# Semaphore baselines and store tracking reworked across the record scatter, edge aggregation, attention maxima and per-tile node passes

A Trainium2 kernel in raw Bass, reviewed for correctness before it was run.

## The reference

~~~python
import numpy as np
import jax
import jax.numpy as jnp
def _softmax(x, axis=-1):
    return jax.nn.softmax(x, axis=axis)
def _gelu(x):
    return jax.nn.gelu(x, approximate=True)
def _silu(x):
    return jax.nn.silu(x)
def _sigmoid(x):
    return jax.nn.sigmoid(x)
def _layernorm(x, axis=-1, eps=1e-05):
    m = jnp.mean(x, axis=axis, keepdims=True)
    v = jnp.var(x, axis=axis, keepdims=True)
    return (x - m) / jnp.sqrt(v + eps)
def _scatter_add(tgt, idx, src, axis=0):
    return tgt.at[idx].add(src)
def _segment_sum(src, seg, n):
    return jax.ops.segment_sum(src, seg, n)
kernel_name = 'mk_gnn_resnorm_d4_gnn_r16_6ef9b5'
def setup_inputs(seed: int=0):
    np.random.seed(seed)
    _w = jnp.asarray
    def _rec_inputs():
        import jax
        import jax.numpy as jnp
        _gk = jax.random.key(seed)
        x = -6.415e-05 + 1 * jax.random.normal(jax.random.fold_in(_gk, 1), (3125, 512), jnp.float32)
        src = jax.random.randint(jax.random.fold_in(_gk, 2), (50000,), 0, 3125, jnp.int32)
        dst = jnp.minimum((3125 * jax.random.uniform(jax.random.fold_in(_gk, 3), (50000,)) ** 2.0).astype(jnp.int32), 49999)
        _o = jnp.argsort(dst, stable=True)
        src = src[_o]
        dst = dst[_o]
        edge_attr_4 = 0.000126197 + 0.999763 * jax.random.normal(jax.random.fold_in(_gk, 11), (50000, 4), jnp.float32)
        edge_weight = jax.random.uniform(jax.random.fold_in(_gk, 13), (50000,), jnp.float32, 0.0, 0.999998)
        return (x, src, dst, edge_attr_4, edge_weight)
    x, src, dst, edge_attr_4, edge_weight = _rec_inputs()
    def _L0_gnn_setup():
        import jax, jax.numpy as jnp
        import numpy as np
        N = 1250
        E = 20000
        IN = 512
        H = 4
        C = 128
        ED = 4
        NEG_SLOPE = 0.2
        BN_EPS = 1e-05
        def _edge_gat(x, edge_index, edge_attr, W, W_edge, att_src, att_dst, att_edge, bias, gamma, beta):
            n = x.shape[0]
            loop = jnp.arange(n, dtype=edge_index.dtype)
            src = jnp.concatenate([edge_index[0], loop])
            dst = jnp.concatenate([edge_index[1], loop])
            ea = jnp.concatenate([edge_attr, jnp.broadcast_to(edge_attr.mean(0), (n, edge_attr.shape[1]))], 0)
            h = (x @ W).reshape(n, H, C)
            a_src = (h * att_src[None]).sum(-1)
            a_dst = (h * att_dst[None]).sum(-1)
            e = (ea @ W_edge).reshape(-1, H, C)
            a_edge = (e * att_edge[None]).sum(-1)
            alpha = a_src[src] + a_dst[dst] + a_edge
            alpha = jax.nn.leaky_relu(alpha, NEG_SLOPE)
            amax = jax.lax.stop_gradient(jax.ops.segment_max(alpha, dst, num_segments=n))
            ex = jnp.exp(alpha - amax[dst])
            denom = jax.ops.segment_sum(ex, dst, num_segments=n)
            att = ex / (denom[dst] + 1e-16)
            msg = h[src] * att[:, :, None]
            out = jax.ops.segment_sum(msg, dst, num_segments=n).reshape(n, H * C) + bias
            mu = out.mean(0)
            var = out.var(0)
            return (out - mu) / jnp.sqrt(var + BN_EPS) * gamma + beta
        key = jax.random.key(seed)
        ks = jax.random.split(key, 10)
        x = jax.random.normal(ks[0], (N, IN), dtype=jnp.float32)
        edge_index = jax.random.randint(ks[1], (2, E), 0, N, dtype=jnp.int64)
        edge_attr = jax.random.normal(ks[2], (E, ED), dtype=jnp.float32)
        W = jax.random.normal(ks[3], (IN, H * C), dtype=jnp.float32) / np.sqrt(IN)
        W_edge = jax.random.normal(ks[4], (ED, H * C), dtype=jnp.float32) / np.sqrt(ED)
        att_src = jax.random.normal(ks[5], (H, C), dtype=jnp.float32) / np.sqrt(C)
        att_dst = jax.random.normal(ks[6], (H, C), dtype=jnp.float32) / np.sqrt(C)
        att_edge = jax.random.normal(ks[7], (H, C), dtype=jnp.float32) / np.sqrt(C)
        bias = jnp.zeros((H * C,), dtype=jnp.float32)
        gamma = jnp.ones((H * C,), dtype=jnp.float32)
        beta = jnp.zeros((H * C,), dtype=jnp.float32)
        return {'x': x, 'edge_index': edge_index, 'edge_attr': edge_attr, 'W': W, 'W_edge': W_edge, 'att_src': att_src, 'att_dst': att_dst, 'att_edge': att_edge, 'bias': bias, 'gamma': gamma, 'beta': beta}
    _L0_gnn_all = _L0_gnn_setup()
    _L0_gnn_in = {k: v for k, v in _L0_gnn_all.items() if k in ('W', 'W_edge', 'att_src', 'att_dst', 'att_edge', 'bias', 'gamma', 'beta')}
    del _L0_gnn_all
    def _L1_gnn_setup():
        import jax, jax.numpy as jnp
        import numpy as np
        EPS = 1e-12
        def _gcn_conv(x, W, b, src, dst, w, n_nodes):
            h = x @ W
            deg = jax.ops.segment_sum(w, dst, num_segments=n_nodes)
            dinv = jnp.where(deg > 0, jax.lax.rsqrt(deg), 0.0)
            norm = dinv[src] * w * dinv[dst]
            out = jax.ops.segment_sum(h[src] * norm[:, None], dst, num_segments=n_nodes)
            return out + b
        key = jax.random.key(seed)
        ks = jax.random.split(key, 6)
        N, E, F_in, F_hid, F_out = (3125, 25000, 512, 256, 512)
        node_features = jax.random.normal(ks[0], (N, F_in), dtype=jnp.float32)
        node_features = node_features / jnp.linalg.norm(node_features, axis=-1, keepdims=True)
        edge_index = jax.random.randint(ks[1], (2, E), 0, N, dtype=jnp.int64)
        edge_weight = jax.random.uniform(ks[2], (E,), dtype=jnp.float32)
        W1 = jax.random.normal(ks[3], (F_in, F_hid), dtype=jnp.float32) / np.sqrt(F_in)
        b1 = jnp.zeros((F_hid,), dtype=jnp.float32)
        W2 = jax.random.normal(ks[4], (F_hid, F_out), dtype=jnp.float32) / np.sqrt(F_hid)
        b2 = jnp.zeros((F_out,), dtype=jnp.float32)
        return {'node_features': node_features, 'edge_index': edge_index, 'edge_weight': edge_weight, 'W1': W1, 'b1': b1, 'W2': W2, 'b2': b2}
    _L1_gnn_all = _L1_gnn_setup()
    _L1_gnn_in = {k: v for k, v in _L1_gnn_all.items() if k in ('W1', 'b1', 'W2', 'b2')}
    del _L1_gnn_all
    def _L2_gnn_setup():
        import jax, jax.numpy as jnp
        import numpy as np
        key = jax.random.key(seed)
        ks = jax.random.split(key, 8)
        n_nodes, n_edges, in_dim, out_dim = (3125, 25000, 512, 512)
        x = jax.random.normal(ks[0], (n_nodes, in_dim), dtype=jnp.float32)
        edge_index = jax.random.randint(ks[1], (2, n_edges), 0, n_nodes, dtype=jnp.int64)
        edge_weight = jax.random.uniform(ks[2], (n_edges,), dtype=jnp.float32)
        s = 1.0 / np.sqrt(in_dim)
        W_self = jax.random.uniform(ks[3], (out_dim, in_dim), minval=-s, maxval=s, dtype=jnp.float32)
        b_self = jax.random.uniform(ks[4], (out_dim,), minval=-s, maxval=s, dtype=jnp.float32)
        W_neigh = jax.random.uniform(ks[5], (out_dim, in_dim), minval=-s, maxval=s, dtype=jnp.float32)
        b_neigh = jax.random.uniform(ks[6], (out_dim,), minval=-s, maxval=s, dtype=jnp.float32)
        return {'x': x, 'edge_index': edge_index, 'edge_weight': edge_weight, 'W_self': W_self, 'b_self': b_self, 'W_neigh': W_neigh, 'b_neigh': b_neigh}
    _L2_gnn_all = _L2_gnn_setup()
    _L2_gnn_in = {k: v for k, v in _L2_gnn_all.items() if k in ('W_self', 'b_self', 'W_neigh', 'b_neigh')}
    del _L2_gnn_all
    def _L3_gnn_setup():
        import jax, jax.numpy as jnp
        import numpy as np
        N_NODES = 3125
        N_EDGES = 100000
        IN_F = 512
        OUT_F = 512
        key = jax.random.key(seed)
        k1, k2, k3, k4, k5 = jax.random.split(key, 5)
        input = jax.random.normal(k1, (N_NODES, IN_F), dtype=jnp.float32)
        edge_index = jax.random.randint(k2, (2, N_EDGES), 0, N_NODES, dtype=jnp.int64)
        edge_vals = jax.random.uniform(k3, (N_EDGES,), dtype=jnp.float32)
        stdv = 1.0 / np.sqrt(OUT_F)
        weight = jax.random.uniform(k4, (IN_F, OUT_F), dtype=jnp.float32, minval=-stdv, maxval=stdv)
        bias = jax.random.uniform(k5, (OUT_F,), dtype=jnp.float32, minval=-stdv, maxval=stdv)
        return {'input': input, 'edge_index': edge_index, 'edge_vals': edge_vals, 'weight': weight, 'bias': bias}
    _L3_gnn_all = _L3_gnn_setup()
    _L3_gnn_in = {k: v for k, v in _L3_gnn_all.items() if k in ('weight', 'bias')}
    del _L3_gnn_all
    return {'x': x, 'src': src, 'dst': dst, 'edge_attr_4': edge_attr_4, 'edge_weight': edge_weight, 'L0_gnn_W': _L0_gnn_in['W'], 'L0_gnn_W_edge': _L0_gnn_in['W_edge'], 'L0_gnn_att_src': _L0_gnn_in['att_src'], 'L0_gnn_att_dst': _L0_gnn_in['att_dst'], 'L0_gnn_att_edge': _L0_gnn_in['att_edge'], 'L0_gnn_bias': _L0_gnn_in['bias'], 'L0_gnn_gamma': _L0_gnn_in['gamma'], 'L0_gnn_beta': _L0_gnn_in['beta'], 'L1_gnn_W1': _L1_gnn_in['W1'], 'L1_gnn_b1': _L1_gnn_in['b1'], 'L1_gnn_W2': _L1_gnn_in['W2'], 'L1_gnn_b2': _L1_gnn_in['b2'], 'L2_gnn_W_self': _L2_gnn_in['W_self'], 'L2_gnn_b_self': _L2_gnn_in['b_self'], 'L2_gnn_W_neigh': _L2_gnn_in['W_neigh'], 'L2_gnn_b_neigh': _L2_gnn_in['b_neigh'], 'L3_gnn_weight': _L3_gnn_in['weight'], 'L3_gnn_bias': _L3_gnn_in['bias']}
def reference(x, src, dst, edge_attr_4, edge_weight, L0_gnn_W, L0_gnn_W_edge, L0_gnn_att_src, L0_gnn_att_dst, L0_gnn_att_edge, L0_gnn_bias, L0_gnn_gamma, L0_gnn_beta, L1_gnn_W1, L1_gnn_b1, L1_gnn_W2, L1_gnn_b2, L2_gnn_W_self, L2_gnn_b_self, L2_gnn_W_neigh, L2_gnn_b_neigh, L3_gnn_weight, L3_gnn_bias):
    import jax
    import jax.numpy as jnp
    def _L0_gnn_ref(x, edge_index, edge_attr, W, W_edge, att_src, att_dst, att_edge, bias, gamma, beta):
        import jax, jax.numpy as jnp
        import numpy as np
        N = 1250
        E = 20000
        IN = 512
        H = 4
        C = 128
        ED = 4
        NEG_SLOPE = 0.2
        BN_EPS = 1e-05
        def _edge_gat(x, edge_index, edge_attr, W, W_edge, att_src, att_dst, att_edge, bias, gamma, beta):
            n = x.shape[0]
            loop = jnp.arange(n, dtype=edge_index.dtype)
            src = jnp.concatenate([edge_index[0], loop])
            dst = jnp.concatenate([edge_index[1], loop])
            ea = jnp.concatenate([edge_attr, jnp.broadcast_to(edge_attr.mean(0), (n, edge_attr.shape[1]))], 0)
            h = (x @ W).reshape(n, H, C)
            a_src = (h * att_src[None]).sum(-1)
            a_dst = (h * att_dst[None]).sum(-1)
            e = (ea @ W_edge).reshape(-1, H, C)
            a_edge = (e * att_edge[None]).sum(-1)
            alpha = a_src[src] + a_dst[dst] + a_edge
            alpha = jax.nn.leaky_relu(alpha, NEG_SLOPE)
            amax = jax.lax.stop_gradient(jax.ops.segment_max(alpha, dst, num_segments=n))
            ex = jnp.exp(alpha - amax[dst])
            denom = jax.ops.segment_sum(ex, dst, num_segments=n)
            att = ex / (denom[dst] + 1e-16)
            msg = h[src] * att[:, :, None]
            out = jax.ops.segment_sum(msg, dst, num_segments=n).reshape(n, H * C) + bias
            mu = out.mean(0)
            var = out.var(0)
            return (out - mu) / jnp.sqrt(var + BN_EPS) * gamma + beta
        return _edge_gat(x, edge_index, edge_attr, W, W_edge, att_src, att_dst, att_edge, bias, gamma, beta)
    def _L1_gnn_ref(node_features, edge_index, edge_weight, W1, b1, W2, b2):
        import jax, jax.numpy as jnp
        import numpy as np
        EPS = 1e-12
        def _gcn_conv(x, W, b, src, dst, w, n_nodes):
            h = x @ W
            deg = jax.ops.segment_sum(w, dst, num_segments=n_nodes)
            dinv = jnp.where(deg > 0, jax.lax.rsqrt(deg), 0.0)
            norm = dinv[src] * w * dinv[dst]
            out = jax.ops.segment_sum(h[src] * norm[:, None], dst, num_segments=n_nodes)
            return out + b
        N = node_features.shape[0]
        loop = jnp.arange(N, dtype=edge_index.dtype)
        src = jnp.concatenate([edge_index[0], loop])
        dst = jnp.concatenate([edge_index[1], loop])
        w = jnp.concatenate([edge_weight, jnp.ones((N,), dtype=edge_weight.dtype)])
        x = _gcn_conv(node_features, W1, b1, src, dst, w, N)
        x = jax.nn.relu(x)
        x = _gcn_conv(x, W2, b2, src, dst, w, N)
        nrm = jnp.linalg.norm(x, axis=-1, keepdims=True)
        return x / jnp.maximum(nrm, EPS)
    def _L2_gnn_ref(x, edge_index, edge_weight, W_self, b_self, W_neigh, b_neigh):
        import jax, jax.numpy as jnp
        import numpy as np
        n_nodes = x.shape[0]
        row, col = (edge_index[0], edge_index[1])
        msg = x[row] * edge_weight[:, None]
        x_neigh = jax.ops.segment_sum(msg, col, num_segments=n_nodes)
        degree = jax.ops.segment_sum(edge_weight, col, num_segments=n_nodes)
        degree = jnp.maximum(degree, 1.0)
        x_neigh = x_neigh / degree[:, None]
        x_self = x @ W_self.T + b_self
        x_neigh = x_neigh @ W_neigh.T + b_neigh
        return x_self + x_neigh
    def _L3_gnn_ref(input, edge_index, edge_vals, weight, bias):
        import jax, jax.numpy as jnp
        import numpy as np
        N_NODES = 3125
        N_EDGES = 100000
        IN_F = 512
        OUT_F = 512
        support = jnp.matmul(input, weight)
        dst, src = (edge_index[0], edge_index[1])
        messages = support[src] * edge_vals[:, None]
        output = jax.ops.segment_sum(messages, dst, num_segments=input.shape[0])
        return output + bias
    edge_index = jnp.stack([src, dst])
    x = _layernorm(x + _L0_gnn_ref(x, edge_index, edge_attr_4, L0_gnn_W, L0_gnn_W_edge, L0_gnn_att_src, L0_gnn_att_dst, L0_gnn_att_edge, L0_gnn_bias, L0_gnn_gamma, L0_gnn_beta), axis=-1)
    x = _layernorm(x + _L1_gnn_ref(x, edge_index, edge_weight, L1_gnn_W1, L1_gnn_b1, L1_gnn_W2, L1_gnn_b2), axis=-1)
    x = _layernorm(x + _L2_gnn_ref(x, edge_index, edge_weight, L2_gnn_W_self, L2_gnn_b_self, L2_gnn_W_neigh, L2_gnn_b_neigh), axis=-1)
    x = _layernorm(x + _L3_gnn_ref(x, edge_index, edge_weight, L3_gnn_weight, L3_gnn_bias), axis=-1)
    return x
_drawn_inputs = setup_inputs
def setup_inputs(seed=0):
    import zlib
    import numpy as np
    out = dict(_drawn_inputs(seed))
    spreads = {'L0_gnn_bias': (0.0, 0.8),
     'L0_gnn_gamma': (1.0, 0.2),
     'L0_gnn_beta': (0.0, 0.1),
     'L1_gnn_b1': (0.0, 0.1),
     'L1_gnn_b2': (0.0, 0.1)}
    factors = {'L3_gnn_bias': 4.457}
    for name, (base, spread) in spreads.items():
        noise = np.random.default_rng([zlib.crc32(name.encode()), seed]).standard_normal(out[name].shape)
        drawn = base * np.exp(spread * noise) if base else spread * noise
        out[name] = jnp.asarray(drawn.astype(out[name].dtype))
    for name, factor in factors.items():
        out[name] = (out[name] * factor).astype(out[name].dtype)
    return out
~~~

## The kernel before

This version passed the check below.

Parts that the change does not touch are left out, as marked.

~~~python
from contextlib import ExitStack
import concourse.bass as bass
from concourse import mybir
FP = mybir.dt.float32
I32 = mybir.dt.int32
BF = mybir.dt.bfloat16
ALU = mybir.AluOpType
ACT = mybir.ActivationFunctionType
AX = mybir.AxisListType
P = 128
N_NODES, F, HEADS, N_EDGES, HID = 3125, 512, 4, 50000, 256
C = F // HEADS
NT = -(-N_NODES // P)
NODES_PAD = NT * P
LAST_ROWS = N_NODES - (NT - 1) * P
BT = 8
EC = -(-N_EDGES // (P * BT)) * BT
EDGES_PAD = P * EC
TILES_USED = (N_EDGES + NT * (P - 1)) // P
TILES = -(-TILES_USED // (2 * BT)) * 2 * BT
TILES_PAD = TILES + BT
TC = TILES_PAD + -(-(EDGES_PAD - N_EDGES) // P)
REC = 8
R_LOCAL, R_OTHER, R_W, R_EA = 0, 1, 2, 4
NEG_SLOPE, EPS_BN, EPS_LN, EPS_DEN, EPS_NORM = 0.2, 1e-5, 1e-5, 1e-16, 1e-12
MASKED = -1e30
ACCW = F + BT
DEN, DEG = F, F + HEADS
TINY = 1e-30
# ... lines 30 to 66 left out
class Scope:
# ... lines 68 to 76 left out
    def sb(self, name, shape, dt=FP):
        return self.ctx.enter_context(self.nc.sbuf_tensor(f"{self.name}_{name}", shape, dt))
    def ps(self, name, shape):
        return self.ctx.enter_context(self.nc.psum_tensor(f"{self.name}_{name}", shape, FP))
    def sem(self, name):
        self.sems.append(self.nc.alloc_semaphore(f"{self.name}_{name}"))
# ... lines 83 to 113 left out
def place(nc, k, name, key_dram, slots, buckets, records, other_dram):
    with Scope(nc, name) as s:
# ... lines 116 to 123 left out
        p_cnt = s.ps("p_cnt", [P, 2 * NT])
        loaded, own, counted, summed = s.sem("loaded"), s.sem("own"), s.sem("counted"), s.sem("summed")
        with nc.Block() as block:
            @block.sync
# ... lines 128 to 131 left out
            def _(pe):
                pe.wait_ge(counted, 1)
                pe.matmul(p_cnt[:, 0:NT], k.before[:, :], cnt[:, :], start=True, stop=True)
                pe.matmul(p_cnt[:, NT:2 * NT], k.ones[:, :], cnt[:, :], start=True, stop=True).then_inc(summed, 1)
            @block.vector
            def _(dve):
# ... lines 138 to 152 left out
                dve.tensor_tensor(cnt[:, :], ends[:, 1:NT + 1], ends[:, 0:NT], ALU.subtract).then_inc(counted, 1)
                dve.wait_ge(summed, 1)
                c.run(dve.tensor_scalar(tiles_i[:, :], p_cnt[:, NT:2 * NT], float(P - 1), None, ALU.add))
                c.run(dve.tensor_scalar(tiles_i[:, :], tiles_i[:, :], 7, None, ALU.arith_shift_right))
# ... lines 157 to 177 left out
def scatter_records(nc, name, records, slots, table, blank):
    with Scope(nc, name) as s:
        rec = s.sb("rec", [P, 2, BT, REC])
        row = s.sb("row", [P, 2, BT], I32)
        blanked, staged = s.sem("blanked"), s.sem("staged")
        written = [s.sem(f"written{h}") for h in range(2)]
        issued = s.sem("issued")
        batches = EC // BT
        with nc.Block() as block:
            @block.sync
            def _(sp):
                sp.dma_start(table.rearrange("(l t) f -> l (t f)", l=P), blank[:, :]).then_inc(blanked, 16)
            @block.scalar
            def _(act):
                def stage(g, h):
                    act.wait_ge(written[h], (g - h) * (BT * 16 // 2))
                    act.copy(row[:, h, :], col(slots, g * BT, BT))
                    act.copy(rec[:, h, :, :], col(records, g * BT, BT)).then_inc(staged, 1)
                with act.Fori(0, (batches - 1) // 2) as i:
                    g = i * 2
                    stage(g, 0)
                    stage(g + 1, 1)
                stage(batches - 1, 0)
            @block.gpsimd
            def _(pool):
                pool.wait_ge(blanked, 16)
                def scatter(g, h):
                    pool.wait_ge(staged, g + 1)
                    pool.sem_inc(issued, 1)
                    for n in range(BT):
                        pool.indirect_dma_start(
                            table, bass.IndirectOffsetOnAxis(row[:, h, n:n + 1], 0),
                            rec[:, h, n, :], None).then_inc(written[h], 16)
                with pool.Fori(0, (batches - 1) // 2) as i:
                    g = i * 2
                    scatter(g, 0)
                    scatter(g + 1, 1)
                scatter(batches - 1, 0)
                pool.wait_ge(written[0], (batches + 1) // 2 * BT * 16)
                pool.wait_ge(written[1], batches // 2 * BT * 16)
def load_records(nc, name, table, rec):
    with Scope(nc, name) as s:
# ... lines 220 to 226 left out
def aggregate(nc, k, name, rec, buckets, table, width, acc, clear):
    RING, AHEAD = 4, 2
    with Scope(nc, name) as s:
        rows = s.sb("rows", [P, BT, width])
        index = s.sb("index", [P, 2, BT], I32)
        hot = s.sb("hot", [P, RING, P])
        part = [s.ps(f"part{i}", [P, F]) for i in range(RING)]
        gathered = [s.sem(f"gathered{n}") for n in range(BT)]
        indexed, granted, hot_ready = s.sem("indexed"), s.sem("granted"), s.sem("hot_ready")
        summed, added, cleared = s.sem("summed"), s.sem("added"), s.sem("cleared")
        other = rec[:, :, R_OTHER].bitcast(I32)
        with nc.Block() as block:
            @block.scalar
            def _(act):
                with act.Fori(0, TILES // BT // 2) as i:
                    g = i * 2
                    for h in range(2):
                        act.wait_ge(summed, g * BT + BT * h)
                        act.copy(index[:, h, :], col(other, g * BT + BT * h, BT)).then_inc(indexed, 1)
            @block.gpsimd
            def _(pool):
                with pool.Fori(0, TILES // BT // 2) as i:
                    g = i * 2
                    for h in range(2):
                        pool.wait_ge(indexed, g + (h + 1))
                        for n in range(BT):
                            pool.wait_ge(summed, g * BT + (h * BT + n + 1))
                            pool.sem_inc(granted, 1)
                            pool.indirect_dma_start(
                                rows[:, n, :], None, table,
                                bass.IndirectOffsetOnAxis(index[:, h, n:n + 1], 0)).then_inc(gathered[n], 16)
            @block.vector
            def _(dve):
                def weigh(j, n):
                    dve.tensor_scalar(hot[:, n % RING, :], k.columns[:, 0:P], col(rec[:, :, R_LOCAL], j),
                                      col(rec[:, :, R_W], j), ALU.is_equal, ALU.mult).then_inc(hot_ready, 1)
                if clear:
                    dve.memset(acc[:, :, 0:width], 0.0).then_inc(cleared, 1)
                    dve.wait_ge(cleared, 1)
                for n in range(AHEAD):
                    weigh(n, n)
                with dve.Fori(0, TILES // BT // 2) as i:
                    g = i * 2
                    for h in range(2):
                        tile = bucket_registers(nc, mybir.EngineType.DVE, buckets, g * BT + h * BT)
                        for n in range(BT):
                            u = h * BT + n
                            dve.wait_ge(summed, g * BT + (u + AHEAD - RING + BT + 1))
                            weigh(g * BT + (u + AHEAD), u + AHEAD)
                            dve.wait_ge(summed, g * BT + (u + BT + 1))
                            dve.wait_ge(added, g * BT + (u + RING))
                            here = acc[:, bass.ds(tile[n], 1), 0:width]
                            dve.tensor_tensor(here, here, part[n % RING][:, 0:width].unsqueeze(1),
                                              ALU.add).then_inc(added, 1)
            @block.tensor
            def _(pe):
                pe.sem_inc(summed, BT)
                pe.sem_inc(added, RING)
                with pe.Fori(0, TILES // BT // 2) as i:
                    g = i * 2
                    for u in range(2 * BT):
                        pe.wait_ge(hot_ready, g * BT + (u + 1))
                        pe.wait_ge(gathered[u % BT], g * 16 + (u // BT + 1) * 16)
                        pe.wait_ge(added, g * BT + (u + 1))
                        pe.matmul(part[u % RING][:, 0:width], hot[:, u % RING, :], rows[:, u % BT, :],
                                  start=True, stop=True).then_inc(summed, 1)
def setup(nc, k, inp, w, blank):
    with Scope(nc, "set") as s:
        w0 = s.sb("w0", [P, F // P, F])
# ... lines 296 to 300 left out
        p_ea = s.ps("p_ea", [P, 4])
        loaded, own, counted, summed = s.sem("loaded"), s.sem("own"), s.sem("counted"), s.sem("summed")
        with nc.Block() as block:
            @block.sync
# ... lines 305 to 312 left out
            def _(pe):
                pe.wait_ge(counted, 1)
                pe.matmul(p_ea[:, :], k.ones[:, :], ea_sum[:, :], start=True, stop=True).then_inc(summed, 1)
            @block.vector
            def _(dve):
# ... lines 318 to 333 left out
                c.run(dve.tensor_reduce(w.v_edge[:, :, :], prod[:, :, :].rearrange(
                    "p a (h c) -> p a h c", h=HEADS), AX.X, ALU.add))
                dve.wait_ge(summed, 1)
                c.run(dve.tensor_scalar(mean_ea[:, :], p_ea[:, :], 1.0 / N_EDGES, None, ALU.mult))
                c.run(dve.tensor_tensor(tmp[:, :, :], w.v_edge[:, :, :].rearrange("p a h -> p h a"),
                                        mean_ea[:, :].unsqueeze(1).broadcast_to([P, HEADS, 4]), ALU.mult))
                c.run(dve.tensor_reduce(w.mean_logit[:, :], tmp[:, :, :], AX.X, ALU.add))
def node_pass(nc, k, s, kt, constants, weights, banks, loads, stores, prepare, n_prepare, finish,
              n_finish, act_steps):
    s.a_t = s.sb("a_t", [P, 2, kt * P])
    p_t = [s.ps(f"p_t{i}", [P, kt * P]) for i in range(2)]
    constant = s.sem("constant")
    loaded = [s.sem(f"loaded{q}") for q in range(4)]
    stored = [s.sem(f"stored{q}") for q in range(2)]
    prepared, turned, copied, multiplied = (s.sem(n) for n in ("prepared", "turned", "copied", "multiplied"))
    finished, own_p, own_f = s.sem("finished"), s.sem("own_p"), s.sem("own_f")
    asked, answered = s.sem("asked"), s.sem("answered")
    n_loads, n_stores = len(loads(0, 0)), len(stores(0, 0))
    n_steps = len(act_steps)
    with nc.Block() as block:
        @block.sync
        def _(sp):
            for to, of in constants:
                sp.dma_start(to, of).then_inc(constant, 16)
            def load(t, q):
                sp.wait_ge(finished, t + 1)
                for to, of in loads(t, q):
                    sp.dma_start(to, of).then_inc(loaded[q], 16)
            if n_loads:
                with sp.Fori(0, (NT - 1) // 4) as i:
                    t = i * 4
                    for q in range(4):
# ... lines 366 to 368 left out
        def _(dve):
            dve.wait_ge(constant, 16 * len(constants))
            def first(t, q):
                if n_loads:
                    dve.wait_ge(loaded[q], uses4(t, q, 16 * n_loads))
                if prepare is None:
                    dve.sem_inc(prepared, 1)
                    return
                dve.wait_ge(turned, t + 1)
                c = Chain(dve, own_p, t * n_prepare)
                prepare(dve, c, t, q).then_inc(prepared, 1)
                assert c.n == n_prepare
            def second(t, q):
                dve.wait_ge(multiplied, t + 3)
                dve.wait_ge(stored[q % 2], (t - q % 2) * (8 * n_stores))
                def through_act(i, instruction):
                    instruction.then_inc(asked, 1)
                    dve.wait_ge(answered, t * n_steps + (i + 1))
                c = Chain(dve, own_f, t * n_finish)
                finish(dve, c, through_act, t, q).then_inc(finished, 1)
                assert c.n == n_finish
            tiles_ahead(dve, first, second)
        @block.tensor
        def _(pe):
            pe.sem_inc(turned, 2)
            pe.sem_inc(copied, 2)
            pe.sem_inc(multiplied, 2)
            pe.sem_inc(finished, 4)
            pe.wait_ge(constant, 16 * len(constants))
            def first(t, q):
# ... lines 399 to 417 left out
                act.wait_ge(multiplied, t + 1)
                act.copy(s.a_t[:, q % 2, :], p_t[q % 2][:, :]).then_inc(copied, 1)
            def second(t, q):
                for i, step in enumerate(act_steps):
                    act.wait_ge(asked, t * n_steps + (i + 1))
                    step(act, t, q).then_inc(answered, 1)
            tiles_ahead(act, first, second)
        @block.gpsimd
        def _(pool):
            def store(t, q):
                pool.wait_ge(finished, t + 5)
                for to, of in stores(t, q):
                    pool.dma_start(to, of).then_inc(stored[q % 2], 16)
            tiles_ahead(pool, nothing, store)
            pool.wait_ge(stored[0], (NT + 1) // 2 * 16 * n_stores)
            pool.wait_ge(stored[1], NT // 2 * 16 * n_stores)
class Norm:
    CHAINED = 3
    def __init__(self, k, s):
        self.k = k
        self.st, self.mv = s.sb("ln_st", [P, 6]), s.sb("ln_mv", [P, 2])
        self.passed = s.sem("ln_passed")
        self.std, self.rstd = s.sb("ln_std", [P, 1]), s.sb("ln_rstd", [P, 1])
    def act_step(self, act, t, q):
        return act.activation(self.std[:, :], self.mv[:, 1:2], ACT.Sqrt, bias=self.k.eps_ln[:, :])
    def apply(self, dve, c, through_act, i, y, out):
        c.run(dve.bn_stats(self.st[:, :], y))
        dve.sem_inc(self.passed, 1)
        through_act(i, dve.bn_aggr(self.mv[:, :], self.st[:, :]))
        c.run(dve.reciprocal(self.rstd[:, :], self.std[:, :]))
        return dve.tensor_scalar(out, y, self.mv[:, 0:1], self.rstd[:, :], ALU.subtract, ALU.mult)
def rows_of(table, t):
    return table[bass.ds(t * P, P), :]
def gat_projection(nc, k, w, inp, x0, h_table, src_table):
    with Scope(nc, "n0") as s:
# ... lines 453 to 459 left out
        node_pass(nc, k, s, F // P,
                  [(w0[:, :, :], inp["W0"].rearrange("(t p) n -> p t n", p=P))],
                  [(0, F, w0), (F, 2 * HEADS, w.w_ext)], banks,
                  lambda t, q: [(s.a[:, q, :], rows_of(x0, t))],
                  lambda t, q: [(rows_of(h_table, t), h[:, q % 2, :]),
                                (rows_of(src_table, t), col(w.node_logit, t * 2 * HEADS, HEADS))],
                  None, 0, finish, 0, [])
def edge_logits(nc, k, w, rec):
# ... lines 468 to 491 left out
def attention_maxima(nc, k, w, rec, buckets, src_table):
    DR = 4
    with Scope(nc, "mx") as s:
# ... lines 495 to 508 left out
        by_node, logits, own, diag_dve, diag_act = (
            s.sem(n) for n in ("by_node", "logits", "own", "diag_dve", "diag_act"))
        masked, reduced, raised = s.sem("masked"), s.sem("reduced"), s.sem("raised")
        other = rec[:, :, R_OTHER].bitcast(I32)
        with nc.Block() as block:
# ... lines 514 to 533 left out
            def _(pool):
                def gather(g, h):
                    pool.wait_ge(indexed, g + 1)
                    pool.sem_inc(granted, 1)
                    for n in range(BT):
                        pool.indirect_dma_start(
                            src[:, h, n, :], None, src_table,
                            bass.IndirectOffsetOnAxis(index[:, h, n:n + 1], 0)).then_inc(gathered[h], 16)
                batches_ahead(pool, gather, nothing, nothing)
                pool.wait_ge(gathered[0], (TILES // BT + 2) // 2 * BT * 16)
            @block.tensor
            def _(pe):
                pe.sem_inc(logits, 2)
                pe.sem_inc(masked, 2 * BT)
                pe.sem_inc(reduced, DR)
                def first(g, h):
                    tile = bucket_registers(nc, mybir.EngineType.PE, buckets, g * BT)
                    pe.wait_ge(hot_ready, g + 1)
                    pe.wait_ge(copied, g * 2)
                    for n in range(BT):
                        last = pe.transpose(p_hot[:, n * P:(n + 1) * P], hot[:, h, n, :], k.ident[:, :])
                        if n % 4 == 3:
                            last.then_inc(turned, 1)
                    pe.wait_ge(copied, g * 2 + 2)
                    pe.wait_ge(logits, g + 2)
                    for n in range(BT):
                        last = pe.matmul(p_node[:, n, :], hot_t[:, n, :],
                                         w.dst_own[:, bass.ds(tile[n], 1), :], start=True, stop=True)
                    last.then_inc(by_node, 1)
                def second(g, h):
                    for n in range(BT):
# ... lines 565 to 567 left out
                        pe.matmul(p_top[n % DR][:, :, :], hot[:, h, n, :], diag[:, n % DR, :, :],
                                  start=True, stop=True).then_inc(masked, 1)
                batches_ahead(pe, first, second, nothing)
            @block.vector
            def _(dve):
# ... lines 573 to 578 left out
                def third(g, h):
                    c = Chain(dve, own, g * 3)
                    dve.wait_ge(gathered[h], (g - h) * (BT * 8) + BT * 16)
                    dve.wait_ge(by_node, g + 1)
                    logit = w.logit[:, bass.ds(g * BT, BT), :]
                    c.run(dve.tensor_tensor(raw[:, :, :], src[:, h, :, :], p_node[:, :, 0:HEADS], ALU.add))
                    c.run(dve.tensor_tensor(raw[:, :, :], raw[:, :, :],
                                            w.attr_logit[:, bass.ds(g * BT, BT), :], ALU.add))
                    c.run(dve.scalar_tensor_tensor(logit, raw[:, :, :], NEG_SLOPE, raw[:, :, :], ALU.mult, ALU.max))
                    dve.tensor_tensor(over[:, h, :, :], logit, p_node[:, :, HEADS:2 * HEADS],
                                      ALU.subtract).then_inc(logits, 1)
                def second(g, h):
                    tile = bucket_registers(nc, mybir.EngineType.DVE, buckets, g * BT)
                    dve.wait_ge(logits, g + 3)
                    def spread(n):
                        dve.wait_ge(masked, g * BT + (n + 1 + 2 * BT - DR))
                        dve.tensor_tensor(
                            diag[:, n % DR, 0:2, :], k.ident[:, :].unsqueeze(1).broadcast_to([P, 2, P]),
                            over[:, h, n, 0:2].unsqueeze(2).broadcast_to([P, 2, P]), ALU.mult).then_inc(diag_dve, 1)
                    def raise_node(n):
                        dve.wait_ge(reduced, g * BT + (n + 1 + DR))
                        dve.wait_ge(raised, g * BT + n)
                        here = w.above[:, bass.ds(tile[n], 1), :]
                        dve.tensor_tensor(here, here, top[:, n, :].unsqueeze(1), ALU.max).then_inc(raised, 1)
                    spread(0)
                    spread(1)
                    for n in range(BT):
                        if n + 2 < BT:
                            spread(n + 2)
                        dve.wait_ge(masked, g * BT + (n + 1 + 2 * BT))
                        dve.tensor_reduce(top[:, n, :], p_top[n % DR][:, :, :], AX.X, ALU.max).then_inc(reduced, 1)
                        if n > 0:
                            raise_node(n - 1)
                    raise_node(BT - 1)
                batches_ahead(dve, first, second, third)
def self_loops(nc, k, w, h_table, acc):
    with Scope(nc, "sl") as s:
# ... lines 616 to 618 left out
        with nc.Block() as block:
            @block.sync
            def _(sp):
                sp.sem_inc(used, 4)
                def load(t, q):
                    sp.wait_ge(used, t + 1)
                    sp.dma_start(h[:, q, :], rows_of(h_table, t)).then_inc(loaded[q], 16)
                tiles_ahead(sp, nothing, load)
            @block.scalar
# ... lines 628 to 631 left out
            def _(dve):
# ... lines 633 to 639 left out
                def scale(t, q):
                    dve.wait_ge(loaded[q], uses4(t, q, 16))
                    dve.tensor_tensor(
                        acc[:, bass.ds(t, 1), 0:F].rearrange("p o (h c) -> p (o h) c", h=HEADS),
                        h[:, q, :].rearrange("p (h c) -> p h c", h=HEADS),
                        w.self_weight[:, bass.ds(t, 1), :].rearrange("p o h -> p (o h)").unsqueeze(2).broadcast_to(
                            [P, HEADS, C]), ALU.mult).then_inc(used, 1)
                tiles_ahead(dve, nothing, scale)
def attention_sums(nc, k, w, rec, buckets, h_table, acc):
    RING = 2
    with Scope(nc, "at") as s:
# ... lines 651 to 657 left out
        p_max = s.ps("p_max", [P, BT, HEADS])
        part = [s.ps(f"part{i}", [P, 2 * F]) for i in range(RING)]
        gathered = [s.sem(f"gathered{n}") for n in range(BT)]
        indexed, granted, hot_ready, turned, copied = (
            s.sem(n) for n in ("indexed", "granted", "hot_ready", "turned", "copied"))
        by_node, shifted, exped = s.sem("by_node"), s.sem("shifted"), s.sem("exped")
        scaled_dve, scaled_act, summed, added = (
            s.sem(n) for n in ("scaled_dve", "scaled_act", "summed", "added"))
        other = rec[:, :, R_OTHER].bitcast(I32)
        with nc.Block() as block:
            @block.scalar
            def _(act):
                def first(g, h):
                    act.wait_ge(summed, g * BT)
                    act.copy(index[:, h, :], col(other, g * BT, BT)).then_inc(indexed, 1)
                    act.wait_ge(by_node, g)
# ... lines 674 to 690 left out
            def _(pool):
                def gather(g, h):
                    pool.wait_ge(indexed, g + 1)
                    for n in range(BT):
                        pool.wait_ge(summed, g * BT + (n + 1))
                        pool.sem_inc(granted, 1)
                        pool.indirect_dma_start(
                            rows[:, n, :], None, h_table,
                            bass.IndirectOffsetOnAxis(index[:, h, n:n + 1], 0)).then_inc(gathered[n], 16)
                with pool.Fori(0, TILES // BT // 2) as i:
                    g = i * 2
# ... lines 702 to 704 left out
            def _(pe):
# ... lines 706 to 721 left out
                def second(g, h):
                    for n in range(BT):
# ... lines 724 to 727 left out
                        pe.matmul(part[n % RING][:, F:F + HEADS + 1], hot[:, h, n, :], att[:, h, n, :],
                                  start=True, stop=True).then_inc(summed, 1)
                batches_ahead(pe, first, second, nothing)
            @block.vector
            def _(dve):
                def first(g, h):
                    dve.wait_ge(summed, g * BT)
                    for n in range(BT):
                        last = dve.tensor_scalar(hot[:, h, n, :], k.columns[:, 0:P],
# ... lines 737 to 744 left out
                def second(g, h):
# ... lines 746 to 753 left out
                    for n in range(BT):
                        if n + 1 < BT:
                            scale(n + 1)
                        dve.wait_ge(summed, g * BT + (n + 1 + BT))
                        dve.wait_ge(added, g * BT + (n + RING))
                        here = acc[:, bass.ds(tile[n], 1), 0:F + HEADS + 1]
                        dve.tensor_tensor(here, here, part[n % RING][:, 0:F + HEADS + 1].unsqueeze(1),
                                          ALU.add).then_inc(added, 1)
                batches_ahead(dve, first, second, third)
def batch_norm(nc, k, w, inp, acc):
    with Scope(nc, "bn") as s:
# ... lines 765 to 768 left out
        p_sum, p_var = s.ps("p_sum", [P, F]), s.ps("p_var", [P, F])
        loaded, own, ready, summed, centred = (s.sem(n) for n in ("loaded", "own", "ready", "summed", "centred"))
        squared, added, rooted, asked = s.sem("squared"), s.sem("added"), s.sem("rooted"), s.sem("asked")
        GROUP = 5
        with nc.Block() as block:
# ... lines 774 to 778 left out
            def _(pe):
                for t in range(NT):
                    pe.wait_ge(ready, t // GROUP + 1)
                    last = pe.matmul(p_sum[:, :], (k.ones if t < NT - 1 else k.last_rows)[:, :],
                                     acc[:, t, 0:F], start=(t == 0), stop=(t == NT - 1))
                last.then_inc(summed, 1)
                for t in range(NT):
                    pe.wait_ge(squared, t + 1)
# ... lines 787 to 801 left out
            def _(dve):
# ... lines 803 to 821 left out
                dve.wait_ge(ready, NT // GROUP)
                dve.wait_ge(summed, 1)
                c.run(dve.tensor_scalar(mean[:, :], p_sum[:, :], 1.0 / N_NODES, None, ALU.mult))
                for g in range(0, NT, GROUP):
# ... lines 826 to 828 left out
                dve.wait_ge(rooted, 2)
                c.run(dve.reciprocal(std[:, :], std[:, :]))
                dve.tensor_tensor(w.bn_scale[:, :], std[:, :], gamma[:, :], ALU.mult)
def gat_output(nc, k, w, inp, x0, x1, scaled, acc):
    with Scope(nc, "n1") as s:
        beta = s.sb("beta", [P, F])
        x = s.sb("x", [P, 4, F])
        y = s.sb("y", [P, 2, F])
        out = s.sb("out", [P, 2, F])
        norm = Norm(k, s)
        constant = s.sem("constant")
        loaded = [s.sem(f"loaded{q}") for q in range(4)]
        stored = [s.sem(f"stored{q}") for q in range(2)]
        own, asked, answered, finished = (s.sem(n) for n in ("own", "asked", "answered", "finished"))
        CHAINED = 5
        with nc.Block() as block:
            @block.sync
            def _(sp):
                sp.dma_start(beta[:, :], inp["beta"].partition_broadcast(P)).then_inc(constant, 16)
                sp.sem_inc(finished, 4)
                def load(t, q):
                    sp.wait_ge(finished, t + 1)
                    sp.dma_start(x[:, q, :], rows_of(x0, t)).then_inc(loaded[q], 16)
                tiles_ahead(sp, nothing, load)
            @block.vector
            def _(dve):
                dve.wait_ge(constant, 16)
                def tile(t, q):
                    c = Chain(dve, own, t * CHAINED)
                    here = acc[:, bass.ds(t, 1), 0:F].rearrange("p o f -> p (o f)")
                    dve.wait_ge(loaded[q], uses4(t, q, 16))
                    dve.tensor_tensor(x[:, q, :], x[:, q, :], beta[:, :], ALU.add)
                    c.run(dve.tensor_tensor(y[:, q % 2, :], here, w.bn_scale[:, :], ALU.mult))
                    c.run(dve.tensor_tensor(y[:, q % 2, :], y[:, q % 2, :], x[:, q, :], ALU.add))
                    def through_act(i, instruction):
                        instruction.then_inc(asked, 1)
                        dve.wait_ge(answered, t + 1)
                    dve.wait_ge(stored[q % 2], (t - q % 2) * (8 * 2))
                    c.run(norm.apply(dve, c, through_act, 0, y[:, q % 2, :], out[:, q % 2, :]))
                    dve.tensor_scalar(here, out[:, q % 2, :], col(w.dinv, t), None, ALU.mult).then_inc(finished, 1)
                    assert c.n == CHAINED
                tiles_ahead(dve, nothing, tile)
            @block.scalar
            def _(act):
                def root(t, q):
                    act.wait_ge(asked, t + 1)
                    norm.act_step(act, t, q).then_inc(answered, 1)
                tiles_ahead(act, nothing, root)
            @block.gpsimd
            def _(pool):
                def store(t, q):
                    pool.wait_ge(finished, t + 5)
                    pool.dma_start(rows_of(x1, t), out[:, q % 2, :]).then_inc(stored[q % 2], 16)
                    pool.dma_start(rows_of(scaled, t), acc[:, bass.ds(t, 1), 0:F]).then_inc(stored[q % 2], 16)
                tiles_ahead(pool, nothing, store)
                pool.wait_ge(stored[0], (NT + 1) // 2 * 32)
                pool.wait_ge(stored[1], NT // 2 * 32)
def gcn_hidden(nc, k, w, inp, scaled_hid, acc):
    with Scope(nc, "n2") as s:
        s.a, s.a_slots = s.sb("a", [P, 2, F]), 2
        w1, b1 = s.sb("w1", [P, F // P, HID]), s.sb("b1", [P, HID])
        hid = s.sb("hid", [P, 2, HID])
        banks = [s.ps(f"bank{i}", [P, HID]) for i in range(2)]
        def prepare(dve, c, t, q):
            return dve.tensor_scalar(s.a[:, q % 2, :].unsqueeze(1), acc[:, bass.ds(t, 1), 0:F],
                                     col(w.dinv, t), None, ALU.mult)
        def finish(dve, c, through_act, t, q):
            c.run(dve.tensor_tensor(hid[:, q % 2, :], banks[q % 2][:, :], b1[:, :], ALU.add))
            return dve.tensor_scalar(acc[:, bass.ds(t, 1), 0:HID], hid[:, q % 2, :].unsqueeze(1), 0.0,
                                     col(w.dinv, t), ALU.max, ALU.mult)
        node_pass(nc, k, s, F // P,
                  [(w1[:, :, :], inp["W1"].rearrange("(t p) n -> p t n", p=P)),
                   (b1[:, :], inp["b1"].partition_broadcast(P))],
                  [(0, HID, w1)], banks, lambda t, q: [],
                  lambda t, q: [(rows_of(scaled_hid, t), acc[:, bass.ds(t, 1), 0:HID])],
                  prepare, 0, finish, 1, [])
def gcn_output(nc, k, w, inp, x1, x2, acc):
    with Scope(nc, "n3") as s:
        s.a, s.a_slots = s.sb("a", [P, 2, HID]), 2
# ... lines 908 to 914 left out
        def prepare(dve, c, t, q):
            return dve.tensor_scalar(s.a[:, q % 2, :].unsqueeze(1), acc[:, bass.ds(t, 1), 0:HID],
                                     col(w.dinv, t), None, ALU.mult)
        def finish(dve, c, through_act, t, q):
            here = y[:, q % 2, :]
            c.run(dve.tensor_tensor(here, banks[q % 2][:, :], b2[:, :], ALU.add))
            c.run(dve.bn_stats(st[:, :], here))
            dve.sem_inc(norm.passed, 1)
            c.run(dve.bn_aggr(mv[:, :], st[:, :]))
            through_act(0, dve.scalar_tensor_tensor(ms[:, :], mv[:, 0:1], mv[:, 0:1], mv[:, 1:2], ALU.mult, ALU.add))
# ... lines 925 to 930 left out
        node_pass(nc, k, s, HID // P,
                  [(w2[:, :, :], inp["W2"].rearrange("(t p) n -> p t n", p=P)),
                   (b2[:, :], inp["b2"].partition_broadcast(P))],
                  [(0, F, w2)], banks, lambda t, q: [(x[:, q, :], rows_of(x1, t))],
                  lambda t, q: [(rows_of(x2, t), out[:, q % 2, :])],
                  prepare, 0, finish, 8, [root, norm.act_step])
def sage_output(nc, k, w, inp, x2, x3, acc):
    with Scope(nc, "n4") as s:
# ... lines 939 to 945 left out
        def prepare(dve, c, t, q):
            dve.tensor_copy(s.a[:, q % 2, 0:F], x[:, q, :])
            return dve.tensor_scalar(s.a[:, q % 2, F:2 * F].unsqueeze(1), acc[:, bass.ds(t, 1), 0:F],
                                     col(w.rdeg, t), None, ALU.mult)
        def finish(dve, c, through_act, t, q):
# ... lines 951 to 955 left out
        node_pass(nc, k, s, 2 * F // P,
                  [(wt[:, 0:F // P, :], inp["W_self_t"].rearrange("(t p) n -> p t n", p=P)),
                   (wt[:, F // P:2 * F // P, :], inp["W_neigh_t"].rearrange("(t p) n -> p t n", p=P)),
                   (b[:, 0, :], inp["b_self"].partition_broadcast(P)),
                   (b[:, 1, :], inp["b_neigh"].partition_broadcast(P))],
                  [(0, F, wt)], banks, lambda t, q: [(x[:, q, :], rows_of(x2, t))],
                  lambda t, q: [(rows_of(x3, t), out[:, q % 2, :])],
                  prepare, 0, finish, 5, [norm.act_step])
def conv_output(nc, k, w, inp, x3, result, acc):
    with Scope(nc, "n5") as s:
# ... lines 966 to 971 left out
        def prepare(dve, c, t, q):
            return dve.tensor_copy(s.a[:, q % 2, :].unsqueeze(1), acc[:, bass.ds(t, 1), 0:F])
        def finish(dve, c, through_act, t, q):
            here = y[:, q % 2, :]
# ... lines 976 to 978 left out
        def store(t, q):
            rows = P if not isinstance(t, int) or t < NT - 1 else LAST_ROWS
            return [(result[bass.ds(t * P, rows), :], out[0:rows, q % 2, :])]
        node_pass(nc, k, s, F // P,
                  [(w3[:, :, :], inp["W3"].rearrange("(t p) n -> p t n", p=P)),
# ... lines 984 to 986 left out
def build(nc, inp, result):
    class Held:
        pass
    def dram(name, shape):
        return nc.dram_tensor(name, shape, FP).ap()
# ... lines 992 to 1043 left out
def kernel(x, src, dst, edge_attr_4, edge_weight, L0_gnn_W, L0_gnn_W_edge, L0_gnn_att_src, L0_gnn_att_dst,
# ... lines 1045 to 1051 left out
    inp = {name: nc.dram_tensor("in_" + name, a.shape, mybir.dt.from_np(a.dtype), kind="ExternalInput").ap()
           for name, a in arrays.items()}
    result = nc.dram_tensor("out_x", (N_NODES, F), FP, kind="ExternalOutput").ap()
# ... lines 1055 to 1084 left out
~~~

## The change

The change raises the starting counts of the flow-control semaphores so that a first use waits on a real credit instead of on zero. The first two scatter stages are peeled out of their loop and run without a reuse wait. In the node passes and the attention output, the two alternating store semaphores become one `stored` count that the Pool engine drains after each tile. Pool then passes the freed slot to the Vector engine through a new `saved` count, which starts with two credits.

~~~diff
--- before.py
+++ after.py
@@ -188,13 +188,16 @@
             def _(sp):
                 sp.dma_start(table.rearrange("(l t) f -> l (t f)", l=P), blank[:, :]).then_inc(blanked, 16)
             @block.scalar
             def _(act):
-                def stage(g, h):
-                    act.wait_ge(written[h], (g - h) * (BT * 16 // 2))
+                def stage(g, h, reused=True):
+                    if reused:
+                        act.wait_ge(written[h], (g - h) * (BT * 16 // 2))
                     act.copy(row[:, h, :], col(slots, g * BT, BT))
                     act.copy(rec[:, h, :, :], col(records, g * BT, BT)).then_inc(staged, 1)
-                with act.Fori(0, (batches - 1) // 2) as i:
+                stage(0, 0, reused=False)
+                stage(1, 1, reused=False)
+                with act.Fori(1, (batches - 1) // 2) as i:
                     g = i * 2
                     stage(g, 0)
                     stage(g + 1, 1)
                 stage(batches - 1, 0)
@@ -240,18 +243,18 @@
             def _(act):
                 with act.Fori(0, TILES // BT // 2) as i:
                     g = i * 2
                     for h in range(2):
-                        act.wait_ge(summed, g * BT + BT * h)
+                        act.wait_ge(summed, g * BT + BT * (h + 1))
                         act.copy(index[:, h, :], col(other, g * BT + BT * h, BT)).then_inc(indexed, 1)
             @block.gpsimd
             def _(pool):
                 with pool.Fori(0, TILES // BT // 2) as i:
                     g = i * 2
                     for h in range(2):
                         pool.wait_ge(indexed, g + (h + 1))
                         for n in range(BT):
-                            pool.wait_ge(summed, g * BT + (h * BT + n + 1))
+                            pool.wait_ge(summed, g * BT + (h * BT + n + 1 + BT))
                             pool.sem_inc(granted, 1)
                             pool.indirect_dma_start(
                                 rows[:, n, :], None, table,
                                 bass.IndirectOffsetOnAxis(index[:, h, n:n + 1], 0)).then_inc(gathered[n], 16)
@@ -270,18 +273,18 @@
                     for h in range(2):
                         tile = bucket_registers(nc, mybir.EngineType.DVE, buckets, g * BT + h * BT)
                         for n in range(BT):
                             u = h * BT + n
-                            dve.wait_ge(summed, g * BT + (u + AHEAD - RING + BT + 1))
+                            dve.wait_ge(summed, g * BT + (u + AHEAD - RING + 2 * BT + 1))
                             weigh(g * BT + (u + AHEAD), u + AHEAD)
-                            dve.wait_ge(summed, g * BT + (u + BT + 1))
+                            dve.wait_ge(summed, g * BT + (u + 2 * BT + 1))
                             dve.wait_ge(added, g * BT + (u + RING))
                             here = acc[:, bass.ds(tile[n], 1), 0:width]
                             dve.tensor_tensor(here, here, part[n % RING][:, 0:width].unsqueeze(1),
                                               ALU.add).then_inc(added, 1)
             @block.tensor
             def _(pe):
-                pe.sem_inc(summed, BT)
+                pe.sem_inc(summed, 2 * BT)
                 pe.sem_inc(added, RING)
                 with pe.Fori(0, TILES // BT // 2) as i:
                     g = i * 2
                     for u in range(2 * BT):
@@ -343,9 +346,9 @@
     s.a_t = s.sb("a_t", [P, 2, kt * P])
     p_t = [s.ps(f"p_t{i}", [P, kt * P]) for i in range(2)]
     constant = s.sem("constant")
     loaded = [s.sem(f"loaded{q}") for q in range(4)]
-    stored = [s.sem(f"stored{q}") for q in range(2)]
+    stored, saved = s.sem("stored"), s.sem("saved")
     prepared, turned, copied, multiplied = (s.sem(n) for n in ("prepared", "turned", "copied", "multiplied"))
     finished, own_p, own_f = s.sem("finished"), s.sem("own_p"), s.sem("own_f")
     asked, answered = s.sem("asked"), s.sem("answered")
     n_loads, n_stores = len(loads(0, 0)), len(stores(0, 0))
@@ -379,9 +382,9 @@
                 prepare(dve, c, t, q).then_inc(prepared, 1)
                 assert c.n == n_prepare
             def second(t, q):
                 dve.wait_ge(multiplied, t + 3)
-                dve.wait_ge(stored[q % 2], (t - q % 2) * (8 * n_stores))
+                dve.wait_ge(saved, t + 1)
                 def through_act(i, instruction):
                     instruction.then_inc(asked, 1)
                     dve.wait_ge(answered, t * n_steps + (i + 1))
                 c = Chain(dve, own_f, t * n_finish)
@@ -426,12 +429,13 @@
         def _(pool):
             def store(t, q):
                 pool.wait_ge(finished, t + 5)
                 for to, of in stores(t, q):
-                    pool.dma_start(to, of).then_inc(stored[q % 2], 16)
+                    pool.dma_start(to, of).then_inc(stored, 16)
+                pool.wait_ge(stored, (t + 1) * (16 * n_stores))
+                pool.sem_inc(saved, 1)
+            pool.sem_inc(saved, 2)
             tiles_ahead(pool, nothing, store)
-            pool.wait_ge(stored[0], (NT + 1) // 2 * 16 * n_stores)
-            pool.wait_ge(stored[1], NT // 2 * 16 * n_stores)
 class Norm:
     CHAINED = 3
     def __init__(self, k, s):
         self.k = k
@@ -545,8 +549,9 @@
             def _(pe):
                 pe.sem_inc(logits, 2)
                 pe.sem_inc(masked, 2 * BT)
                 pe.sem_inc(reduced, DR)
+                pe.sem_inc(raised, 1)
                 def first(g, h):
                     tile = bucket_registers(nc, mybir.EngineType.PE, buckets, g * BT)
                     pe.wait_ge(hot_ready, g + 1)
                     pe.wait_ge(copied, g * 2)
@@ -596,9 +601,9 @@
                             diag[:, n % DR, 0:2, :], k.ident[:, :].unsqueeze(1).broadcast_to([P, 2, P]),
                             over[:, h, n, 0:2].unsqueeze(2).broadcast_to([P, 2, P]), ALU.mult).then_inc(diag_dve, 1)
                     def raise_node(n):
                         dve.wait_ge(reduced, g * BT + (n + 1 + DR))
-                        dve.wait_ge(raised, g * BT + n)
+                        dve.wait_ge(raised, g * BT + (n + 1))
                         here = w.above[:, bass.ds(tile[n], 1), :]
                         dve.tensor_tensor(here, here, top[:, n, :].unsqueeze(1), ALU.max).then_inc(raised, 1)
                     spread(0)
                     spread(1)
@@ -837,9 +842,9 @@
         out = s.sb("out", [P, 2, F])
         norm = Norm(k, s)
         constant = s.sem("constant")
         loaded = [s.sem(f"loaded{q}") for q in range(4)]
-        stored = [s.sem(f"stored{q}") for q in range(2)]
+        stored, saved = s.sem("stored"), s.sem("saved")
         own, asked, answered, finished = (s.sem(n) for n in ("own", "asked", "answered", "finished"))
         CHAINED = 5
         with nc.Block() as block:
             @block.sync
@@ -862,9 +867,9 @@
                     c.run(dve.tensor_tensor(y[:, q % 2, :], y[:, q % 2, :], x[:, q, :], ALU.add))
                     def through_act(i, instruction):
                         instruction.then_inc(asked, 1)
                         dve.wait_ge(answered, t + 1)
-                    dve.wait_ge(stored[q % 2], (t - q % 2) * (8 * 2))
+                    dve.wait_ge(saved, t + 1)
                     c.run(norm.apply(dve, c, through_act, 0, y[:, q % 2, :], out[:, q % 2, :]))
                     dve.tensor_scalar(here, out[:, q % 2, :], col(w.dinv, t), None, ALU.mult).then_inc(finished, 1)
                     assert c.n == CHAINED
                 tiles_ahead(dve, nothing, tile)
@@ -877,13 +882,14 @@
             @block.gpsimd
             def _(pool):
                 def store(t, q):
                     pool.wait_ge(finished, t + 5)
-                    pool.dma_start(rows_of(x1, t), out[:, q % 2, :]).then_inc(stored[q % 2], 16)
-                    pool.dma_start(rows_of(scaled, t), acc[:, bass.ds(t, 1), 0:F]).then_inc(stored[q % 2], 16)
+                    pool.dma_start(rows_of(x1, t), out[:, q % 2, :]).then_inc(stored, 16)
+                    pool.dma_start(rows_of(scaled, t), acc[:, bass.ds(t, 1), 0:F]).then_inc(stored, 16)
+                    pool.wait_ge(stored, (t + 1) * 32)
+                    pool.sem_inc(saved, 1)
+                pool.sem_inc(saved, 2)
                 tiles_ahead(pool, nothing, store)
-                pool.wait_ge(stored[0], (NT + 1) // 2 * 32)
-                pool.wait_ge(stored[1], NT // 2 * 32)
 def gcn_hidden(nc, k, w, inp, scaled_hid, acc):
     with Scope(nc, "n2") as s:
         s.a, s.a_slots = s.sb("a", [P, 2, F]), 2
         w1, b1 = s.sb("w1", [P, F // P, HID]), s.sb("b1", [P, HID])
~~~

## The check

The check is the build for the chip, then a run in the instruction-level simulator with its race detector on. The run must end, and the outputs must be finite and agree with the reference within bounds. The ways it can end:

A. it passes
B. a data race: two accesses to the same memory (SBUF, PSUM or DRAM) that nothing orders, a PSUM bank conflict among them
C. a semaphore race: a wait that different increments can meet, or an increment or clear that is not ordered with a wait and can change what the wait sees
D. deadlock or hang: instructions wait on each other for ever, whether the build finds the cycle, the simulator stops, or the run times out
E. NaN or inf turns up in an output or on the way
F. wrong values: finite, but they differ from the reference by more than the check allows
G. a read of memory that was never written or still holds another tile's data, or an access out of bounds
H. the build refuses the kernel: no space, an operand or instruction that the hardware rules do not allow, or a check of the builder such as low-precision accumulation
I. the chip stops the program with an error

## The review, before the run

Sizes used below: NT = 25, EC = 392, so `batches` = 49. TILES = 416, which gives 26 trips of 16 tiles.

**Node-pass stores (largest rewrite).** DVE writes the double-buffered outputs and Pool's DMAs read them.
- Pool starts with `pool.sem_inc(saved, 2)`. Per tile it waits `finished`, issues the DMAs, waits `(t + 1) * (16 * n_stores)`, then increments `saved`.
- DVE waits `saved >= t + 1`. Tiles 0 and 1 pass on the two credits. Tile 2 needs 3, which means store 0 has landed, and that is the last reader of slot 0.
- With `n_stores` = 2 the waits are 32, 64, …, 800. Tile t+1's DMAs are issued only after tile t's full count. No other tile's increments can therefore meet the wait, and a partial count cannot satisfy it. The Trainium skill's DMA page says only the full count proves that the data landed.
- There is no cycle. Store t needs tile t finished, and tile t needs store t−2.
- The removed final waits are covered, because the last `store` waits for 25 × 16 × `n_stores` before Pool leaves the block.

**`gat_output`.** The shape is the same with a fixed 32 per tile. `dve.wait_ge(saved, t + 1)` stands before `norm.apply`, which writes `out[:, q % 2, :]`. The second DMA reads a different `acc` tile each time, so it has no reuse hazard. The path DMA → `stored` → Pool → `saved` → DVE is a complete chain.

**`aggregate`.** `summed` now starts at 16 instead of 8. All its waits are visible, and each moves by exactly 8.
- ACT waits 8·(b+1) for batch b, so tiles done ≥ 8·(b−1). Batch b−2, the last user of `index[:, h, :]`, is finished.
- Pool waits U+9, so tile U−8, the last reader of `rows[:, n, :]`, is done.
- `weigh` at U waits U+15, so tile U−2 is done. That tile held the `hot` slot that U+2 takes, with RING = 4.
- The accumulate waits U+17, so tile U is done.
- PE does not wait on `summed`. The first-trip values 8, 9 and 15 are all met by the initial 16, so startup does not block. `added`, and with it the PSUM slot reuse, is untouched.

**`scatter_records`.** Stages 0 and 1 use fresh halves and skip the wait. `Fori(1, 24)` then covers g = 2..47, and the tail handles 48, so 49 stages match Pool's 49 scatters.
- g = 2, h = 0 waits 128, and g = 3, h = 1 also waits 128. That is eight DMAs of 16 in each half.
- g = 48 waits 3072 = 24 × 128, and 24 even batches precede it.
- Batch g+2 cannot be issued before batch g has fully landed, so counts of different batches do not mix in `written[h]`.

**`raised`.** PE adds one, and `raise_node` waits `g * BT + (n + 1)`. The first wait can be met only by PE's increment, since DVE has not yet added any. Later waits still require the previous `raise_node` to be complete. This keeps the read-modify-write of `w.above` ordered when neighbouring tiles share a bucket. The mixed PE and DVE increments follow the existing `added` and `reduced` pattern.

**Other checks.**
- Semaphore count per scope is unchanged, because two `stored` become `stored` plus `saved`. The names are unique within each scope.
- Largest values are `stored` 800 and `summed` 432, both below the existing `written[0]` of 3200.
- Shapes, dtypes, PSUM start flags and arithmetic are untouched, and no new memory is read.
- `(t + 1) * k` is the same kind of loop-register expression the old waits used.
- A Pool wait followed by `sem_inc` already occurs with `granted` and `issued`.

**Least trusted place.** The Pool drain in `node_pass` deserves the least trust. It relies on `tiles_ahead`, which is not shown, calling `store` once per tile in ascending order. The old alternating counts relied on the same order. An unseen wait on `raised` in `attention_maxima` would be the other risk. No visible data needs one, because `top` and `w.above` are used there only by DVE.

Chances: A 90%, B 3%, C 2%, D 2%, E 0.5%, F 0.5%, G 0.5%, H 1%, I 0.5%.

Forecast: A

## The result

The version passed the check.

## Which parts matter

Each of these was run through the same check:

- the change without its part at lines 253 to 276 (from `pool.wait_ge(summed, g * BT + (h * BT + n + 1))`) of the kernel before: read memory that it had not written, or went out of bounds ("RuntimeError: Attempt to read data for psum tensor g1_part0 (id: 20) accessed memory that's potentially conflicting with /   - bn_p_sum (line 80, ")
- the change without its part at lines 841 to 885 (from `stored = [s.sem(f"stored{q}") for q in range(2)]`) of the kernel before: passed the check

## Why

**`aggregate`: the starting count and its waits move together.** The start is now `pe.sem_inc(summed, 2 * BT)`, which is 16, where it was 8. Each of the four printed waits on `summed` rises by 8, so every wait asks for the same completed work as before. For tile U:

- ACT, filling batch b, waits 8·(b+1). Batch b−2, the last user of that `index` half, is then summed.
- Pool waits U+9. Tile U−8, the last reader of `rows[:, n, :]`, is then summed.
- `weigh` waits U+15. Tile U−2, which held the `hot` slot that tile U+2 takes, is then summed.
- The accumulate waits U+17. Tile U itself is then summed.

The first three are met at the start by 16. The accumulate's first wait, 17, is not met until PE's first matmul has completed.

The run without the part at lines 253 to 276 shows what a partial shift does. It keeps the start of 16 but restores the old Pool and DVE waits. On the first trip at u = 0 the accumulate then waits for 9, which 16 already meets. Its `added` wait of 4 is met by `pe.sem_inc(added, RING)`. PE may still be waiting for `gathered[0]`, so DVE can read `part[0]` before any matmul has written it. The tool reported a read of `g1_part0` conflicting with `bn_p_sum`, which fits. That run does not separate the Pool wait from the two DVE waits.

The opposite slip, new waits with the old start of 8, would hang by count. Pool's `pool.wait_ge(summed, …)` stands before its first `indirect_dma_start` and would need 9. PE's `pe.wait_ge(gathered[u % BT], …)` stands before the matmul that would supply the ninth count. Each would wait for the other. Not run.

**Store slots.** `dve.wait_ge(saved, t + 1)` passes tiles 0 and 1 on the two credits. Tile 2 needs a third count, which Pool gives only after the wait on `stored` shows that store 0 has landed. Where the stored output has two slots, as `out` in `gat_output`, that store was reading the slot that tile 2 rewrites, and a third credit would let tile 2 overwrite it in flight. In `gcn_hidden` the store reads a different `acc` tile each time. Not run.

With the part at lines 841 to 885 left out, `gat_output` goes back to its two alternating semaphores, and the kernel still passes. The rewrite there passes too, but is not needed for this check. Whether the same holds for `node_pass` was not run.

**`scatter_records`.** Two peeled stages, 46 from `Fori(1, 24)` and one tail stage make 49, equal to Pool's 49 scatters. The peeled stages skip a wait that computed to zero. The first remaining waits, g = 2 and g = 3, each ask for 128, which is eight DMAs of 16. Leaving the loop at `Fori(0, …)` after the peel would stage batches 0 and 1 twice and put `staged` ahead of the data. Not run.

**`raised`.** One credit from PE and a wait of `g * BT + (n + 1)` still require every earlier `raise_node`. Without the credit, DVE's first wait would stand in front of the only other printed increment. With the credit but the old wait, the previous update of `w.above` need not be complete when two tiles share a bucket. Neither was run.

**Not settled.** `node_pass`, the scatter and `raised` were never reverted alone. `tiles_ahead` and `batches_ahead` are among the lines left out.

## On a chip

The pass says nothing about how long Pool stalls in the new per-tile wait, nor whether the timing on silicon exposes anything else; no chip run is shown. The store order rests on Pool waiting for the complete `stored` count, which agrees with the Trainium skill's DMA page: only the full count shows that the data has landed.

## The review in hindsight

The forecast was right. The deciding step was counting `aggregate`: "All its waits are visible, and each moves by exactly 8", followed by working each wait back to a completed tile. The run that restored three of those waits failed on a PSUM read, so the pass depends on this arithmetic; the node-pass, scatter and `raised` parts were not tested alone.

The store analysis also held. It found the two credits, the third count for tile 2 and the absence of a cycle, and the passing kernel agrees.

The runs do not settle the ranking. The review put the node-pass stores first and trusted the Pool drain least. The `aggregate` run put back only part of one coupled change, the `gat_output` run put back a whole scheme, and no part of `node_pass` was put back. Their different endings therefore do not say which place was riskier, and nothing run speaks against the drain analysis.

## What to carry to other kernels

When a semaphore's starting count changes, list every wait on it in every engine and check that each moves by the same amount. Then find the first wait that must have a completed instruction behind it, like the accumulate's 17 here, and confirm that the starting count alone cannot meet it. Here a start of 16 against an unmoved wait of 9 led to a PSUM read before the first matmul. When one semaphore counts several DMAs, wait for the sum of everything issued on it, since a partial count does not show which transfer has landed.
